# A change to a kernel

A Trainium2 kernel in raw Bass. Each change is traced through the code before it is run; then its result is given, and at the end why.

## The inputs

From the reference program:

~~~python
kernel_name = 'mk_xattn_seq_d4_seqx_r4_88f8f2'
~~~

The reference program's inputs, by name, type and shape:

~~~text
x: float32 [32, 128, 1024]
ctx_4096: float32 [32, 128, 1024]
mask_Bx1x4096_ff1: float32 [32, 1, 1024]
L0_xattn_W_in: float32 [384, 128]
L0_xattn_b_in: float32 [384]
L0_xattn_W_out: float32 [128, 128]
L0_xattn_b_out: float32 [128]
L1_xattn_Wq: float32 [1024, 1024]
L1_xattn_Aq: float32 [1024, 16]
L1_xattn_Bq: float32 [16, 1024]
L1_xattn_Wk: float32 [1024, 256]
L1_xattn_Ak: float32 [1024, 16]
L1_xattn_Bk: float32 [16, 256]
L1_xattn_Wv: float32 [1024, 256]
L1_xattn_Av: float32 [1024, 16]
L1_xattn_Bv: float32 [16, 256]
L1_xattn_Wo: float32 [1024, 1024]
L1_xattn_Ao: float32 [1024, 16]
L1_xattn_Bo: float32 [16, 1024]
L2_xattn_W_in: float32 [384, 128]
L2_xattn_b_in: float32 [384]
L2_xattn_W_out: float32 [128, 128]
L2_xattn_b_out: float32 [128]
L3_xattn_W1: float32 [6, 6]
L3_xattn_g1: float32 [6]
L3_xattn_b1: float32 [6]
L3_xattn_W2: float32 [3, 6]
L3_xattn_g2: float32 [3]
L3_xattn_b2: float32 [3]
L3_xattn_W3: float32 [1, 3]
L3_xattn_g3: float32 [1]
L3_xattn_b3: float32 [1]
~~~

## The kernel

This version passes the check below. Parts that the changes do not touch are left out, as marked.

~~~python
import numpy as np
import concourse.bass as bass
from concourse import mybir
from contextlib import ExitStack
B, C, T = 32, 128, 1024
H0, CHUNK = 8, 64
D0 = C // H0
NH, NKV = 32, 8
HD = T // NH
R = 16
LORA = 32.0 / 16.0
KNN = 30
# ... lines 13 to 28 left out
def program(nc, x_in, ctx_in, mask_in, w_in, b_qkv, w_out, wq, wk, wv, wo, at, bq, bk, bv, bo,
# ... lines 30 to 36 left out
    GR = P
# ... lines 38 to 40 left out
    COLS = PARTS * PCOLS
    CW = 512
    NCH = COLS // CW
    PCH = PCOLS // CW
    stack = ExitStack()
    with stack:
        def sb(name, shape, dt=f32):
            return stack.enter_context(nc.sbuf_tensor(name, shape, dt))
        def sem(name):
            return stack.enter_context(nc.semaphore(name))
# ... lines 51 to 85 left out
        S = [S01[:, n * T:(n + 1) * T] for n in range(2)]
# ... lines 87 to 137 left out
        neg_part = con[96:102, 239:240]
        iota64 = con[:, 243:307]
        xxcol = sb("xxcol", [P, NT])
        mx = [sb(f"mx{n}", [P, 16]) for n in range(2)]
        sm = [sb(f"sm{n}", [P, 16]) for n in range(2)]
        bst = sb("bst", [P, 2, 6])
        mv = sb("mv", [P, 2])
        std = sb("std", [P, 1])
        rstd, drop = sb("rstd", [P, 1]), sb("drop", [P, 1])
        small = sb("small", [P, 20])
        att_mx = mb[:, 0:NB * NT]
        LROWS = [slice(64 * r, 64 * r + R) for r in range(2)]
        loraA = [reg[rows, 0:3072] for rows in LROWS]
        loraO = [kexp[rows, 0:1024] for rows in LROWS]
        loraB = [gat[rows, 0:2560] for rows in LROWS]
        def pb(name, n):
            return stack.enter_context(nc.psum_tensor(name, [P, 512 * n], f32))
        SC = [pb("SCA", 2), pb("SCB", 2)]
        TP = pb("TP", 2)
        PD = pb("PD", 1)
        MISC = pb("MISC", 1)
        w_ld, lora_ps, lora_done, bo_ps, prep_done = (sem(n) for n in (
            "w_ld", "lora_ps", "lora_done", "bo_ps", "prep_done"))
        lora_ld = sem("lora_ld")
        w1_ld = [sem(f"w1_ld{n}") for n in range(4)]
        ctx_ld, x_ld, mask_ld, x3_st, table_st, sph_st = (sem(n) for n in (
            "ctx_ld", "x_ld", "mask_ld", "x3_st", "table_st", "sph_st"))
        idx_read, gather_step, gather_ready, split_ready, split_evac, lo_st, id_st, oh_done, nb_ready, nb_used = (
            sem(n) for n in ("idx_read", "gather_step", "gather_ready", "split_ready", "split_evac", "lo_st", "id_st",
                             "oh_done", "nb_ready", "nb_used"))
        oh_ld = [sem(f"oh_ld{n}") for n in range(NOH)]
        ctxT_ready, xx_ready, pd_ready, q_ready, k_ready, v_ready, v1_ready, hT_ready = (sem(n) for n in (
            "ctxT_ready", "xx_ready", "pd_ready", "q_ready", "k_ready", "v_ready", "v1_ready", "hT_ready"))
        scores_ready, probsT_ready, av_ready, oproj_ready, x3T_ready = (sem(n) for n in (
            "scores_ready", "probsT_ready", "av_ready", "oproj_ready", "x3T_ready"))
        sq_done, xx_evac, ctxT_evac, pd_evac, q_evac, k_evac, v1_evac, hT_evac = (sem(n) for n in (
            "sq_done", "xx_evac", "ctxT_evac", "pd_evac", "q_evac", "k_evac", "v1_evac", "hT_evac"))
        kexp_done, exp_done, et_evac, ot_evac, std_done, tab_done, sqrt_done, atan_done = (sem(n) for n in (
            "kexp_done", "exp_done", "et_evac", "ot_evac", "std_done", "tab_done", "sqrt_done", "atan_done"))
        hm_ready, norm_done, ot_ready = (sem(n) for n in ("hm_ready", "norm_done", "ot_ready"))
        pick_step = sem("pick_step")
        proj_evac, sum_done, blend_step = (sem(n) for n in ("proj_evac", "sum_done", "blend_step"))
        scale_done = sem("scale_done")
        search_step = [sem(f"search_step{n}") for n in range(2)]
        pair_ready, pair_evac, k1_done, res_done, ahead_ld = (sem(n) for n in (
            "pair_ready", "pair_evac", "k1_done", "res_done", "ahead_ld"))
        dve_step, v2_evac, front_done, topk_done, oproj_used, xl_done, var_done = (sem(n) for n in (
            "dve_step", "v2_evac", "front_done", "topk_done", "oproj_used", "xl_done", "var_done"))
        xx_step, xx_parts = sem("xx_step"), sem("xx_parts")
        bias_ready, side_ready = sem("bias_ready"), sem("side_ready")
        own_saved, rel_done, sq_in, atan_in, sph_done, crd_done = (sem(n) for n in (
            "own_saved", "rel_done", "sq_in", "atan_in", "sph_done", "crd_done"))
        rel_step, side_step, turn_step, div_in, div_done = (sem(n) for n in (
            "rel_step", "side_step", "turn_step", "div_in", "div_done"))
# ... lines 192 to 199 stand in the diff
        chunk_ready, wt_done, fin_ready, out_done = (sem(n) for n in (
            "chunk_ready", "wt_done", "fin_ready", "out_done"))
        idl_ld, x3T_ld, x3_ld, out_st = ([sem(f"{w}{n}") for n in range(2)] for w in (
            "idl_ld", "x3T_ld", "x3_ld", "out_st"))
        chan = lambda rows, n, width: arena[0:rows, bass.ds(n * width, width)]
        hstat = reg[:, 0:2 * 6 * NCH].rearrange("p (j n) -> p j n", j=2)
        MK = kexp[:, 0:mlp_k.shape[1]]
        o = 0
        k1 = MK[0:GR, o:o + 5 * 2 * GR].rearrange("p (a n) -> p a n", a=5); o += 5 * 2 * GR
        k2 = MK[0:GR, o:o + 2 * GR].rearrange("p (h n) -> p h n", h=2); o += 2 * GR
        k3 = MK[0:GR, o:o + G]; o += G
        group_mean = MK[0:GR, o:o + GR]; o += GR
        all_mean = MK[0:G, o:o + P]; o += P
        g1, b1, g2, b2, g3, b3 = (MK[:, o + a:o + b] for a, b in ((0, 2), (2, 4), (4, 5), (5, 6), (6, 7), (7, 8)))
        L1w = ET[0:GR, 0:2 * GR]
        act2 = [S[0], S[1], pd[0]]
        att = arena[:, 0:TOTAL]
        att_part = lambda q: att[:, q * GB * PAIRS:(q + 1) * GB * PAIRS]
        def load_part(eng, q):
            for a in range(2):
                eng.dma_start(arena[64 * a:64 * a + HR, q * PCOLS:(q + 1) * PCOLS],
                              sph_dram[q, a, :, :, :, :, :].rearrange("c f g p w -> (c f g) (p w)")).then_inc(part_ld[q], 16)
        LV, HV = 16, 64
        UC = 64
        free = arena[:, B * PAIRS:]
        BD = [free[0:GROWS, n * UC * 64:(n + 1) * UC * 64].rearrange("r (h p j l) -> r h p j l", h=2, p=32, l=LV)
              for n in range(2)]
        WT = [w.rearrange("p (l c j) -> p l c j", l=LV, j=4) for w in (free[:, 8192:12288], reg[:, 0:4096])]
        X3D = [w.rearrange("p (l c) -> p l c", l=LV) for w in (free[:, 12288:14336], kexp[:, :])]
        A1 = [gat[0:GROWS, n * 2048:(n + 1) * 2048].rearrange("r (h p c) -> r h p c", h=2, p=16) for n in range(2)]
        BA = [w[0:GROWS, :].rearrange("r (c l) -> r c l", l=LV) for w in (S01, pd01)]
        ob = [X1[:, :], ET[:, :]]
        x3b = [ctx, X0]
        idl = [ctxT[:, :, :].rearrange("p t c -> p (t c)")[0:GROWS, n * 256:(n + 1) * 256] for n in range(2)]
        Ltmp = ctxT[:, :, :].rearrange("p t c -> p (t c)")[0:GROWS, 512:768]
        Lf = [maskT[0:GROWS, n * 256:(n + 1) * 256] for n in range(2)]
        Hf = [maskT[0:GROWS, 512 + n * 256:768 + n * 256] for n in range(2)]
        attn = [OT[:, n * PAIRS:(n + 1) * PAIRS].rearrange("p (t k) -> p t k", t=NT) for n in range(2)]
        attT = [TP[0:GROWS, n * 512:n * 512 + 256] for n in range(2)]
        FIN = [PD, MISC]
        hmv = small[:, 0:4].rearrange("p (j s) -> p j s", j=2)
        stat, mean, tstd, dev = (small[:, o:o + 2] for o in (4, 6, 8, 10))
        gain, shift = small[:, 12:16], small[:, 16:20]
        def roots(act, i):
            act.wait_ge(sq_in, i + 1)
            nc.scalar.activation(roots_of, roots_of, ACT.Sqrt)
            nc.scalar.activation(hyp, hyp, ACT.Sqrt)
            nc.scalar.activation(rel_x, rel_x, ACT.Abs).then_inc(sqrt_done, 1)
        def angles(act, i):
            act.wait_ge(atan_in, i + 1)
            nc.scalar.activation(sph[:, 1:3, :], sph[:, 1:3, :], ACT.Arctan).then_inc(atan_done, 1)
        BLK = stack.enter_context(nc.Block())
        waited = sem("waited")
        def settle(eng):
            eng.sem_inc(waited, 1)
# ... lines 255 to 261 left out
        def _(sp):
# ... lines 263 to 302 left out
            with sp.Fori(0, NB // 2) as pair:
# ... lines 304 to 319 left out
            for q in range(PARTS):
                sp.wait_ge(l3_seen, (q + 1) * PCH // 2)
# ... lines 322 to 344 left out
            with sp.Fori(0, NB // 2 - 1) as pair:
# ... lines 346 to 356 left out
        def _(pool):
# ... lines 358 to 366 left out
            pool.sem_inc(idx_read, 1)
# ... lines 368 to 397 left out
            def sides(i, part=None):
# ... lines 399 to 421 left out
                if part in (None, 3):
# ... lines 423 to 425 left out
                    pool.sem_inc(sq_in, 1)
            def tangents(i, part=None):
# ... lines 428 to 443 left out
                if part in (None, 1):
# ... lines 445 to 449 left out
                    pool.sem_inc(atan_in, 1)
# ... lines 451 to 480 left out
            pool.sem_inc(sph_done, 1)
# ... lines 482 to 554 left out
            with pool.Fori(0, NB // 2) as pair:
# ... lines 556 to 564 left out
            pool.sem_inc(lh_done, 2)
# ... lines 566 to 581 left out
            with pool.Fori(0, NB // 2) as pair:
# ... lines 583 to 585 left out
        def _(pe):
            mm = nc.tensor.matmul
            pe.wait_ge(lora_ld, 16 * 12)
            for n, (W, kc, w) in enumerate(WCHUNKS):
                if n >= 2:
                    pe.wait_ge(lora_done, n - 1)
                for c in range(0, w, 512):
                    r = c // 512 if w > 512 else n % 2
                    last = mm(SC[n % 2][:, c:min(c + 512, w)], A_OF[r][id(W)][:, kc * P:(kc + 1) * P],
# ... lines 595 to 651 left out
            pe.sem_inc(nb_ready, NOH)
            pe.sem_inc(scores_ready, 1)
            pe.sem_inc(av_ready, 2)
            def rounds(i):
                def keys(s):
# ... lines 657 to 660 left out
                    for h in range(2):
                        last = mm(SC[1][:, h * 512:(h + 1) * 512], WL[s][:, 128:256], ctx[:, h * 512:(h + 1) * 512],
                                  start=True, stop=True)
                    last.then_inc(k_ready, 1)
                def queries(s):
# ... lines 666 to 669 left out
                    for h in range(2):
                        last = mm(SC[0][:, h * 512:(h + 1) * 512], WL[s][:, 0:128], ctx[:, h * 512:(h + 1) * 512],
                                  start=True, stop=True)
                    last.then_inc(q_ready, 1)
                def chunk_values(s):
                    pe.wait_ge(*((proj_evac, i * 2 + 1) if s else (oproj_used, i + 1)))
                    own = WL[s][:, 256:384].rearrange("p (q e d) -> p q e d", e=2, d=D0)
                    for n in range(T // CHUNK):
                        for h in range(2):
                            last = mm(TP[64 * h:64 * h + 64, n * 64:(n + 1) * 64],
                                      ctx[:, n * CHUNK:(n + 1) * CHUNK], own[:, :, h, :], start=True, stop=True)
                    last.then_inc(v_ready, 1)
                def turn_context():
                    pe.wait_ge(v2_evac, i * 2 + 1)
                    for t in range(NT):
                        last = nc.tensor.transpose(TP[:, t * P:(t + 1) * P], ctx[:, t * P:(t + 1) * P], ident)
                    last.then_inc(ctxT_ready, 1)
                def turn_hidden():
                    pe.wait_ge(v2_evac, i * 2 + 2)
                    pe.wait_ge(xl_done, i * 2 + 2)
                    for kc in range(KC):
                        last = nc.tensor.transpose(TP[:, kc * P:(kc + 1) * P], X1[:, kc * P:(kc + 1) * P], ident)
                    last.then_inc(hT_ready, 1)
                def full_keys():
                    pe.wait_ge(ctxT_evac, i + 1)
                    pe.wait_ge(et_evac, i * 24 + 12)
                    for c in range(2):
                        for kc in range(KC):
                            last = mm(SC[1][:, c * P:(c + 1) * P], Wk[:, kc, c * P:(c + 1) * P], ctxT[:, kc, :],
                                      start=(kc == 0), stop=(kc == KC - 1))
                    last.then_inc(k_ready, 1)
                def full_values():
                    pe.wait_ge(ctxT_evac, i + 1)
                    pe.wait_ge(et_evac, i * 24 + 12)
                    for kc in range(KC):
                        last = mm(SC[1][:, 512:768], ctxT[:, kc, :], Wv[:, kc, :], start=(kc == 0), stop=(kc == KC - 1))
# ... lines 706 to 714 left out
                def scores(s, g):
                    pe.wait_ge(et_evac, i * 24 + 8 * s + 2 * g + 2)
                    if s == 2:
# ... lines 718 to 720 left out
                        for b in range(2):
                            c = 2 * g + b
                            for half in range(2):
                                rows, o = slice(64 * half, 64 * half + 64), half * 512 + b * 256
                                last = mm(SC[g % 2][:, o:o + 256], q1[rows, c * P:(c + 1) * P],
# ... lines 726 to 736 left out
                    bias = mbias[:, g * 128:(g + 1) * 128].rearrange("p (b k) -> p b k", b=2)
                    for half in range(2):
                        mm(SC[g % 2][:, half * 512:(half + 1) * 512], side[:, :],
                           bias.unsqueeze(2).broadcast_to([6, 2, 4, CHUNK]), start=True, stop=False)
                    wide = kexp[:, (g % 2) * T:(g % 2 + 1) * T].rearrange("p (h t) -> p h t", h=4)
                    for j in range(4):
                        for half in range(2):
                            k = j ^ half
                            c, o, rows = 4 * g + k, half * 512 + (j // 2) * 256, slice(64 * half, 64 * half + 64)
                            last = mm(SC[g % 2][64 * (k % 2):64 * (k % 2) + 64, o:o + 256],
# ... lines 747 to 750 left out
                def turn_probs(s, h):
                    pe.wait_ge(exp_done, i * 24 + 8 * s + h + 1)
                    for j in range(4):
                        o = h % 2 * 512 + j * P
                        last = nc.tensor.transpose(SC[h // 2 % 2][:, o:o + P], S[h // 2 % 2][:, o:o + P], ident)
                    last.then_inc(probsT_ready, 1)
                def weigh(s, h):
# ... lines 758 to 770 left out
                    for b in range(2):
                        if s == 2:
                            c = 2 * g + b
                            for j in (2 * bank, 2 * bank + 1):
                                o = bank * 512 + b * 256 + j % 2 * P
                                d = base + (4 * b + j) * (HD + 1)
                                last = mm(TP[:, d:d + HD + 1], ET[:, o:o + P],
                                          V1[:, c // 4 * 4 + j, :], start=True, stop=True)
                            continue
                        for pair in (2 * bank, 2 * bank + 1):
                            for half in range(2):
                                o = bank * 512 + b * 256 + pair % 2 * P + 64 * half
                                d = base + (4 * b + pair) * 2 * VW
                                last = mm(TP[64 * half:64 * half + 64, d:d + 2 * VW],
# ... lines 785 to 788 left out
                def outputs(n):
                    pe.wait_ge(norm_done, i * 12 + n + 1)
                    for b in range(2):
                        o = n % 2 * 512 + b * P
                        last = nc.tensor.transpose(TP[:, o:o + P], on[n % 2][:, b * P:(b + 1) * P], ident)
                    last.then_inc(ot_ready, 1)
                def project(s):
                    pe.wait_ge(ot_evac, i * 12 + 4 * s + 4)
                    for h in range(2):
                        last = mm(TP[:, h * 512:(h + 1) * 512], WL[s][:, 384:512], OT[:, h * 512:(h + 1) * 512],
                                  start=True, stop=True)
                    last.then_inc(oproj_ready, 1)
                def project_full(h):
                    pe.wait_ge(ot_evac, i * 12 + 12)
                    pe.wait_ge(et_evac, i * 24 + 26)
                    for c in range(KC):
                        last = mm(SC[0][:, h * 512:(h + 1) * 512], OT[:, c * P:(c + 1) * P],
# ... lines 806 to 903 left out
                turn_probs(2, 2)
                turn_probs(2, 3)
                weigh(2, 0)
                weigh(2, 1)
                weigh(2, 2)
                turn_probs(2, 4)
                weigh(2, 3)
                scores(2, 3)
                outputs(8)
                outputs(9)
                distance(i, 7, 1, (pd_evac, i * 16 + 15))
                fill(i, 10, MISC)
                turn_probs(2, 5)
                turn_probs(2, 6)
                norms(i + 1, 0, (pd_evac, i * 16 + 16))
                turn_probs(2, 7)
                weigh(2, 4)
                weigh(2, 5)
                weigh(2, 6)
                weigh(2, 7)
                norms(i + 1, 1, (xx_evac, i * 3 + 4))
                fill(i, 11, MISC)
                outputs(10)
                outputs(11)
                norms(i + 1, 2, (xx_evac, i * 3 + 5))
                project_full(0)
                project_full(1)
                distance(i + 1, 0, 0, (xx_evac, i * 3 + 6))
                distance(i + 1, 0, 1, (pd_evac, i * 16 + 17))
            with pe.Fori(0, NB // 2) as pair:
                for u in range(2):
                    rounds(pair * 2 + u)
            pe.wait_ge(pd_evac, NB * 16 + 2)
            x3_half(NB, 0)
            x3_half(NB, 1, (tab_done, NB * 2 + 1))
            split(NB)
            pe.wait_ge(split_evac, NB + 1)
            pe.wait_ge(tab_done, NB * 2 + 2)
            def first_layer(n, u):
                for h in range(2):
                    for a in range(2):
                        rows, o = slice(64 * a, 64 * a + HR), 64 * a
                        last = mm(SC[u][o:o + 64, h * CW:(h + 1) * CW], L1w[rows, h * GR + 64 * a:h * GR + 64 * a + 64],
                                  arena[rows, n * CW:(n + 1) * CW], start=True, stop=True)
                last.then_inc(l1_ready, 1)
            pe.wait_ge(coef_done, 1)
            pe.wait_ge(part_ld[0], 32)
            for n in range(PCH):
                if n >= AHEAD:
                    fill(NB, n - AHEAD, (MISC, PD)[(n - AHEAD) % 2], 1)
                pe.wait_ge(l1_seen, n + 1)
                first_layer(n, n % 2)
            for n in range(PCH - AHEAD, GROUPS):
                fill(NB, n, (MISC, PD)[n % 2], 1)
            def second_layer(n, u):
                pe.wait_ge(h1_done, n + 1)
                pe.wait_ge(h2_done, n + 1)
                for h in range(2):
                    for a in range(2):
                        rows = slice(64 * a, 64 * a + HR)
                        last = mm(TP[64 * a:64 * a + 64, u * CW:(u + 1) * CW], k2[rows, h, 64 * a:64 * a + 64],
                                  S[u][rows, h * CW:(h + 1) * CW], start=(h == 0), stop=(h == 1))
                last.then_inc(l2_ready, 1)
            def norm_sums(l):
                for n in range(2):
                    pe.wait_ge(stat_in, 2 * l + n + 1)
                    if l < 2:
                        w = 2 - l
                        mm(PD[0:GR, 0:w], group_mean, stat[0:GR, 0:w], start=True, stop=True).then_inc(stat_ps, 1)
                    else:
                        mm(PD[:, 0:1], all_mean, stat[0:G, 0:1], start=True, stop=True).then_inc(stat_ps, 1)
            pe.sem_inc(l2_ready, 2)
            pe.sem_inc(l3_ready, 3)
            for q in range(1, PARTS):
                pe.wait_ge(part_ld[q], 32)
                for n in range(q * PCH, (q + 1) * PCH):
                    pe.wait_ge(l1_seen, n + 1)
                    first_layer(n, n % 2)
            norm_sums(0)
            pe.wait_ge(coef_done, 2)
            first_layer(0, 0)
            for n in range(NCH - 1):
                pe.wait_ge(h1_lin, n + 2)
                first_layer(n + 1, (n + 1) % 2)
                second_layer(n, n % 2)
            second_layer(NCH - 1, 1)
            norm_sums(1)
            with pe.Fori(0, PARTS) as i:
                for u in range(PCH // 2):
                    n = i * (PCH // 2) + u
                    pe.wait_ge(a2_done, n + 1)
                    pe.wait_ge(h3_done, n + 1)
                    for h in range(2):
                        last = mm(SC[u % 2][0:G, h * CW:(h + 1) * CW], k3, act2[u % 3][0:GR, h * CW:(h + 1) * CW],
                                  start=True, stop=True)
                    last.then_inc(l3_ready, 1)
            norm_sums(2)
            def transposes(i, par):
                pe.wait_ge(attn_done, i + 1)
                pe.wait_ge(ba_done, i * 2 + 2)
                for half in range(2):
                    last = nc.tensor.transpose(attT[par][:, half * P:(half + 1) * P],
                                               attn[par][:, 4 * half:4 * half + 4, :].rearrange("p t k -> p (t k)"), ident)
                last.then_inc(attT_ready, 1)
            def chunk(i, c):
                v = c // 2
                pe.wait_ge(a_done, i * 8 + c + 17)
                if c % 2 == 0:
                    pe.wait_ge(bd_done, i * 4 + v + 5)
                pe.wait_ge(wt_done, i * 8 + c + 1)
                settle(pe)
                for p in range(16):
                    for h in range(2):
                        last = mm(SC[c % 2][64 * h:64 * h + 64, p * 64:(p + 1) * 64], A1[c % 2][:, h, p, :],
# ... lines 1018 to 1059 left out
            pe.sem_inc(attT_ready, 2)
            pe.sem_inc(chunk_ready, 4)
            pe.sem_inc(fin_ready, 4)
# ... lines 1063 to 1065 left out
            with pe.Fori(0, (NB - 4) // 4) as four:
# ... lines 1067 to 1071 left out
        def _(act):
            A = nc.scalar.activation
            act.wait_ge(w_ld, N_WLD)
            for n in range(2):
                A(bqs[:, n:n + 1], bL[:, n, 0:1], ACT.Copy, scale=0.25)
            act.dma_start(ctx[:, :], ctx_in[0, :, :]).then_inc(ctx_ld, 16)
            def norms(b, part, reused=True):
# ... lines 1079 to 1081 left out
                if part < 2:
                    A(xxrow[0:96, part * 512:(part + 1) * 512], PD[0:96, :], ACT.Copy, scale=-0.5).then_inc(xx_evac, 1)
                else:
                    A(xxcol[:, :], PD[:, 0:NT], ACT.Copy).then_inc(xx_evac, 1)
                    act.wait_ge(xx_evac, b * 3 + 3)
            def distance(b, t, h, reused=True):
# ... lines 1088 to 1090 left out
                A(pd[t % 2][:, h * 512:(h + 1) * 512], PD[:, :], ACT.Identity,
                  bias=xxcol[:, t:t + 1], scale=2.0).then_inc(pd_evac, 1)
            def split_evacuate(i):
                act.wait_ge(split_ready, i + 1)
                A(loT[:, :], MISC[0:GROWS, 0:256], ACT.Copy)
                A(idT[:, :], MISC[0:GROWS, 256:512], ACT.Copy).then_inc(split_evac, 1)
            act.wait_ge(ctx_ld, 16)
            A(X0[:, :], ctx[:, :], ACT.Square).then_inc(sq_done, 1)
# ... lines 1099 to 1102 left out
            def x3_half(i, h):
                act.wait_ge(x3T_ready, i * 2 + h + 1)
                A(hT_flat[:, h * 512:(h + 1) * 512], PD[:, :], ACT.Copy).then_inc(tab_done, 1)
            act.sem_inc(et_evac, 4)
            def rounds(i):
                def key_evacuate(s):
# ... lines 1109 to 1111 left out
                    A(kT, SC[1][:, :], ACT.Identity, bias=bL[:, s, 1:2]).then_inc(k_evac, 1)
                    act.wait_ge(k_evac, i * 3 + 2 * s + 1)
                def query_evacuate(s):
# ... lines 1115 to 1117 left out
                    A(q_sb, SC[0][:, :], ACT.Identity, bias=bqs[:, s:s + 1], scale=0.25).then_inc(q_evac, 1)
                def value_evacuate(s):
                    act.wait_ge(v_ready, i * 2 + s + 1)
                    for h in range(2):
                        rows = slice(64 * h, 64 * h + 64)
                        last = A(V2[rows, :, h, 0:D0], TP[rows, :].rearrange("p (c d) -> p c d", d=D0), ACT.Copy)
                    last.then_inc(v2_evac, 1)
                def expand(s, g):
                    act.wait_ge(scores_ready, i * 24 + 1 + max(0, 8 * s + 2 * g - 2))
                    for h in range(4):
                        o = (g % 2) * T + h * 256
                        last = A(kexp[:, o:o + 256], kT[:, g * 256:(g + 1) * 256], ACT.Copy, scale=headmask[:, h:h + 1])
                    last.then_inc(kexp_done, 1)
                def context_evacuate():
# ... lines 1132 to 1134 left out
                    A(ctxT[:, :, :].rearrange("p t c -> p (t c)"), TP[:, :], ACT.Copy).then_inc(ctxT_evac, 1)
                def hidden_evacuate():
                    act.wait_ge(table_st, i * 16 + 16)
                    act.wait_ge(hT_ready, i + 1)
                    A(hT_flat, TP[:, :], ACT.Copy).then_inc(hT_evac, 1)
                def full_key_evacuate():
                    act.wait_ge(k_ready, i * 3 + 2)
                    A(k1_plain, SC[1][:, 0:256], ACT.Copy).then_inc(k_evac, 1)
                    act.wait_ge(k_evac, i * 3 + 2)
                def full_value_evacuate():
                    act.wait_ge(v1_ready, i + 1)
                    A(V1[:, :, 0:HD], SC[1][:, 512:768].rearrange("p (h d) -> p h d", d=HD), ACT.Copy).then_inc(v1_evac, 1)
                def expand_full():
                    act.wait_ge(scores_ready, i * 24 + 15)
                    halves = kexp[:, 0:512].rearrange("p (c j t) -> p c j t", c=2, j=2)
                    for j in range(2):
                        last = A(halves[:, :, j, :], k1_plain.rearrange("p (c t) -> p c t", c=2), ACT.Copy,
                                 scale=pairmask[:, j:j + 1])
                    last.then_inc(k1_done, 1)
                def pair_evacuate(pair):
                    act.wait_ge(pair_ready, i * 4 + pair + 1)
                    A(q1[:, pair * 256:(pair + 1) * 256], PD[:, 0:256], ACT.Copy,
                      scale=float(HD) ** -0.5).then_inc(pair_evac, 1)
                def exponentials(s, h):
                    keys, g, half = (P if s == 2 else CHUNK), h // 2 % 2, h % 2
                    act.wait_ge(front_done, i * 12 + 4 * s + h // 2 + 1)
                    for r in range(half * 512 // keys, (half + 1) * 512 // keys):
                        last = A(S[g][:, r * keys:(r + 1) * keys], SC[g][:, r * keys:(r + 1) * keys],
                                 ACT.Exp, bias=mx[g][:, r:r + 1])
                    last.then_inc(exp_done, 1)
                def evict(s, h):
# ... lines 1166 to 1168 left out
                    A(ET[:, o:o + 512], SC[h // 2 % 2][:, o:o + 512], ACT.Copy).then_inc(et_evac, 1)
                def output(n):
                    act.wait_ge(ot_ready, i * 12 + n + 1)
                    A(OT[:, n % 4 * 256:(n % 4 + 1) * 256], TP[:, n % 2 * 512:n % 2 * 512 + 256],
                      ACT.Copy).then_inc(ot_evac, 1)
                def pick(n):
                    act.wait_ge(nb_ready, i * GROUPS + n + NOH + 1)
                    act.wait_ge(crd_done, i * GROUPS + n + 1)
                    A(prod[:, :, :, :].rearrange("p k t c -> p (k t c)"), MISC[:, 0:6 * OHROWS * NT],
                      ACT.Copy).then_inc(nb_used, 1)
                def square():
                    act.wait_ge(ahead_ld, i * 16 + 16)
                    act.wait_ge(res_done, i + 2)
                    A(X0[:, :], hT_flat, ACT.Square).then_inc(sq_done, 1)
                def deviation(n):
                    act.wait_ge(var_done, i * 2 + n + 1)
                    A(std[:, :], mv[:, 1:2], ACT.Sqrt, bias=eps).then_inc(std_done, 1)
                def apply(n, y):
                    act.wait_ge(scale_done, i * 2 + n + 1)
                    A(y[:, :], y[:, :], ACT.Identity, bias=drop[:, :], scale=rstd[:, :]).then_inc(xl_done, 1)
                def project_evacuate(s, y):
                    act.wait_ge(oproj_ready, i * 3 + s + 1)
                    A(y[:, :], TP[:, :], ACT.Identity, bias=bof[:, s:s + 1]).then_inc(proj_evac, 1)
# ... lines 1192 to 1296 left out
                exponentials(1, 7)
                exponentials(2, 0)
                exponentials(2, 1)
                distance(i, 6, 0)
                evict(1, 6)
                pick(8)
                evict(1, 7)
                evict(2, 0)
                evict(2, 1)
                output(6)
                output(7)
                distance(i, 6, 1)
                exponentials(2, 2)
                project_evacuate(1, X0)
                exponentials(2, 3)
                exponentials(2, 4)
                exponentials(2, 5)
                evict(2, 2)
                evict(2, 3)
                evict(2, 4)
                pick(9)
                distance(i, 7, 0)
                output(8)
                square()
                distance(i, 7, 1)
                exponentials(2, 6)
                exponentials(2, 7)
                output(9)
                evict(2, 5)
                pick(10)
                evict(2, 6)
                load_context()
                evict(2, 7)
                norms(i + 1, 0)
                norms(i + 1, 1)
                angles(act, i)
                output(10)
                output(11)
                pick(11)
                norms(i + 1, 2)
                distance(i + 1, 0, 0)
                deviation(1)
                distance(i + 1, 0, 1)
                apply(1, X0)
            with act.Fori(0, NB // 2) as pair:
                for u in range(2):
                    rounds(pair * 2 + u)
            act.wait_ge(xl_done, NB * 2 + 1)
            act.dma_start(x3_dram[NB - 1, :, :], X0[:, :]).then_inc(x3_st, 16)
            for h in range(2):
                x3_half(NB, h)
            act.wait_ge(tab_done, NB * 2 + 2)
            act.dma_start(table_dram[NB - 1, :, :].rearrange("(t p) r -> p t r", p=P), tab).then_inc(table_st, 16)
            split_evacuate(NB)
            for b in (NB, NB + 1):
# ... lines 1352 to 1357 stand in the diff
                w = 2 if l == 0 else 1
# ... lines 1359 to 1373 stand in the diff
                settle(act)
                A(act2[u % 3][0:GR, :], chan(GR, n, 2 * CW), ACT.Identity,
                  scale=gain[0:GR, 2:3], bias=shift[0:GR, 2:3]).then_inc(a2_lin, 1)
            def logits(n, u):
                act.wait_ge(l3_ready, n + 4)
                settle(act)
                A(chan(G, n, 2 * CW), SC[u % 2][0:G, :], ACT.Copy).then_inc(h3_done, 1)
            def third_part(first, last):
                for u in range(PCH // 2):
                    if not last or u + 2 < PCH // 2:
                        second_norm(first + u + 2, u + 2)
                    logits(first + u, u)
            for n in range(2):
                second_norm(n, n)
            if PARTS > 1:
                with act.Fori(0, PARTS - 1) as i:
                    third_part(i * (PCH // 2), False)
            third_part((PARTS - 1) * (PCH // 2), True)
            norm_root(2, P)
            act.wait_ge(att_ld, 16 * PIECES * PARTS)
            for q in range(PARTS):
                A(att_part(q), att_part(q), ACT.Identity, scale=gain[:, 3:4], bias=shift[:, 3:4]).then_inc(att_lin, 1)
            def exponentials(q):
                act.wait_ge(att_in, q + 1)
                A(att_part(q), att_part(q), ACT.Exp).then_inc(att_exp, 1)
            for q in range(PARTS):
                exponentials(q)
            def blocks(i, v, part):
                half, w = v // 2, v % 2
                if part == 0:
                    act.wait_ge(ba_done, i * 2 + half + 5)
                    act.wait_ge(chunk_ready, i * 8 + 2 * v + 2)
                src = BA[half].rearrange("r (h p) l -> r h p l", h=2)[:, :, 32 * w:32 * w + 32, :]
                for j in (2 * part, 2 * part + 1):
                    last = A(BD[v % 2][:, :, :, j, :], src, ACT.Copy, scale=blockmask[0:GROWS, j:j + 1])
                if part:
                    last.then_inc(bd_done, 1)
            def columns(i, c):
                half = c // 4
                act.wait_ge(chunk_ready, i * 8 + c + 5)
                if c % 4 == 0:
                    act.wait_ge(fin_ready, i * 2 + half + 3)
                A(WT[half][:, :, c % 4 * 16:c % 4 * 16 + 16, :].rearrange("p l c j -> p l (c j)"),
                  SC[c % 2][:, :].rearrange("p (n l) -> p l n", l=LV), ACT.Copy).then_inc(wt_done, 1)
            def aggregate(i, last=False):
                for v in (1, 2):
                    blocks(i, v, 0)
                    blocks(i, v, 1)
                    columns(i, 2 * v - 2)
                    columns(i, 2 * v - 1)
                blocks(i, 3, 0)
                columns(i, 4)
                blocks(i, 3, 1)
                columns(i, 5)
                if not last:
# ... lines 1429 to 1432 left out
            act.sem_inc(bd_done, 4)
            act.sem_inc(wt_done, 2)
            blocks(0, 0, 0)
            blocks(0, 0, 1)
            with act.Fori(0, NB // 4 - 1) as four:
# ... lines 1438 to 1443 left out
        def _(dve):
            V = nc.vector
            dve.sem_inc(nb_used, 1)
            dve.sem_inc(topk_done, 1)
            dve.sem_inc(oproj_used, 1)
            dve.sem_inc(xl_done, 1)
            dve.sem_inc(bias_ready, 1)
            dve.sem_inc(res_done, 1)
            V.memset(V1[:, :, HD:HD + 1], 1.0)
            for n, (W, kc, w) in enumerate(WCHUNKS):
# ... lines 1454 to 1456 left out
                V.scalar_tensor_tensor(W[:, kc, :], SC[n % 2][:, 0:w], LORA, W[:, kc, :],
# ... lines 1458 to 1491 left out
            def rounds(i):
# ... lines 1493 to 1523 left out
                def front(s, g):
# ... lines 1525 to 1527 left out
                    V.reduce_max(mx[g % 2][:, 0:rows], SC[g % 2][:, :].rearrange("p (r k) -> p r k", k=keys), AX.X,
                                 negate=True).then_inc(front_done, 1)
                def normalise(n):
# ... lines 1531 to 1535 left out
                    got = TP[:, n % 2 * 512:n % 2 * 512 + rows * (width + 1)].rearrange("p (r d) -> p r d", d=width + 1)
# ... lines 1537 to 1540 left out
                def full_residual():
# ... lines 1542 to 1544 left out
                    step(V.tensor_tensor(X0[:, :], SC[0][:, :], X1[:, :], ALU.add))
                    dve.sem_inc(oproj_used, 1)
                def moments(y):
                    if y is X1:
                        dve.wait_ge(sum_done, i + 1)
                    for h in range(2):
                        last = V.bn_stats(bst[:, h, :], y[:, h * 512:(h + 1) * 512])
# ... lines 1552 to 1595 left out
                divide(i)
                search(3, 7, 8)
                onehot(i, 7)
                onehot(i, 8)
                search(4, 0, 2)
                search(3, 8, 9)
                search(4, 2, 3)
                front(1, 2)
                search(4, 3, 6)
                normalise(4)
                search(4, 6, 7)
                search(3, 9, 11)
                search(4, 7, 9)
                front(1, 3)
                normalise(5)
                onehot(i, 9)
                search(4, 9, 11)
                onehot(i, 10)
                front(2, 0)
                search(5, 0, 4)
                normalise(6)
                normalise(7)
                search(5, 4, 6)
                onehot(i, 11)
                front(2, 1)
                front(2, 2)
                search(5, 6, 9)
                search(6, 0, 1)
                search(5, 9, 10)
                normalise(8)
                search(5, 10, 11)
                normalise(9)
                front(2, 3)
                search(6, 1, 4)
                search(7, 0, 3)
                normalise(10)
                normalise(11)
                search(7, 3, 5)
                search(6, 4, 6)
                search(7, 5, 9)
                search(6, 6, 7)
                search(7, 9, 10)
                search(6, 7, 11)
                search(7, 10, 11)
                full_residual()
                moments(X0)
                scaled(1)
                assert chain[0] == DVE_STEPS, chain[0]
            with dve.Fori(0, NB // 2) as pair:
                for u in range(2):
                    rounds(pair * 2 + u)
            tail = [0]
            def step_tail(ins):
                tail[0] += 1
                ins.then_inc(dve_step, 1)
# ... lines 1651 to 1657 stand in the diff
            step(V.tensor_tensor(k1[:, 2, :], k1[:, 2, :], k1[:, 4, :], ALU.add))
            step(V.scalar_tensor_tensor(L1w, k1[:, 2, :], -1.0 / 3.0, L1w, ALU.mult, ALU.add))
            dve.sem_inc(coef_done, 1)
            def stats(n, u):
                dve.wait_ge(l1_ready, n + 1)
                settle(dve)
                for h in range(2):
                    last = V.bn_stats(hstat[0:GR, h, bass.ds(n * 6, 6)], SC[u][0:GR, h * CW:(h + 1) * CW])
                last.then_inc(l1_seen, 1)
            def first_stats(lo, hi):
                with dve.Fori(lo, hi) as i:
                    for u in range(2):
                        stats(i * 2 + u, u)
            for n in range(AHEAD):
                stats(n, n % 2)
            onehot(NB, 0)
            for n in range(GROUPS):
                if n + 1 < GROUPS:
                    onehot(NB, n + 1)
                consume(NB, n, (MISC, PD)[n % 2])
                if n == 6:
                    divide(NB)
                if n + AHEAD < PCH:
                    stats(n + AHEAD, n % 2)
            for q in range(1, PARTS):
                first_stats(q * PCH // 2, (q + 1) * PCH // 2)
                if q == 1:
                    divide(NB + 1)
            def batch_norm(l, rows, out_rows, g, b):
                w, o = ((2, 0), (1, 2), (1, 3))[l]
                settle(dve)
                for j in range(w):
                    last = V.bn_aggr(hmv[0:rows, j, :], hstat[0:rows, j, :])
                step(last)
                step(V.tensor_copy(stat[0:rows, 0:w], hmv[0:rows, 0:w, 0]))
                dve.sem_inc(stat_in, 1)
                dve.wait_ge(stat_ps, 2 * l + 1)
                step(V.tensor_copy(mean[0:out_rows, 0:w], PD[0:out_rows, 0:w]))
                step(V.tensor_tensor(dev[0:rows, 0:w], hmv[0:rows, 0:w, 0], mean[0:rows, 0:w], ALU.subtract))
                step(V.tensor_tensor(dev[0:rows, 0:w], dev[0:rows, 0:w], dev[0:rows, 0:w], ALU.mult))
                step(V.tensor_tensor(stat[0:rows, 0:w], dev[0:rows, 0:w], hmv[0:rows, 0:w, 1], ALU.add))
                dve.sem_inc(stat_in, 1)
                dve.wait_ge(tstd_done, l + 1)
                gain_l, shift_l = gain[0:out_rows, o:o + w], shift[0:out_rows, o:o + w]
                step(V.reciprocal(gain_l, tstd[0:out_rows, 0:w]))
                step(V.tensor_tensor(gain_l, gain_l, g[0:out_rows, :], ALU.mult))
                step(V.tensor_tensor(dev[0:out_rows, 0:w], gain_l, mean[0:out_rows, 0:w], ALU.mult))
                step(V.tensor_tensor(shift_l, b[0:out_rows, :], dev[0:out_rows, 0:w], ALU.subtract))
                dve.sem_inc(coef_done, 1)
            dve.wait_ge(l1_seen, NCH + 2)
            batch_norm(0, GR, GR, g1, b1)
            def leaky(buf, n, lin, done):
# ... lines 1710 to 1729 stand in the diff
                settle(dve)
                for h in range(2):
                    last = V.bn_stats(hstat[0:G, 0, bass.ds(n * 12 + h * 6, 6)], chan(G, n * 2 + h, CW))
                last.then_inc(l3_seen, 1)
            def third_part(first, last):
                for u in range(PCH // 2):
                    if not last or u + 2 < PCH // 2:
                        leaky(act2[(u + 2) % 3], first + u + 3, a2_lin, a2_done)
                    third_stats(first + u)
            for n in range(2):
                leaky(act2[n], n + 1, a2_lin, a2_done)
            if PARTS > 1:
                with dve.Fori(0, PARTS - 1) as i:
                    third_part(i * (PCH // 2), False)
            third_part((PARTS - 1) * (PCH // 2), True)
            dve.wait_ge(l3_seen, NCH // 2)
            batch_norm(2, G, P, g3, b3)
            rows = GB * NT
            parts = [(att_part(q).rearrange("p (r k) -> p r k", k=KNN), att_mx[:, q * rows:(q + 1) * rows])
                     for q in range(PARTS)]
            def shifted(q):
                a, m = parts[q]
                dve.wait_ge(att_lin, q + 1)
                step(V.scalar_tensor_tensor(a, a, 0.2, a, ALU.mult, ALU.max))
                step(V.reduce_max(m, a, AX.X))
                V.tensor_tensor(a, a, m.unsqueeze(2).broadcast_to([P, rows, KNN]), ALU.subtract).then_inc(att_in, 1)
            for q in range(PARTS):
                shifted(q)
            for q in range(PARTS):
                a, m = parts[q]
                dve.wait_ge(att_exp, q + 1)
                step(V.reduce_sum(m, a, AX.X))
                step(V.reciprocal(m, m))
            def normalise(i, par):
                dve.wait_ge(attT_ready, i + 1)
                settle(dve)
                V.tensor_tensor(attn[par], att[:, bass.ds(i * PAIRS, PAIRS)].rearrange("p (t k) -> p t k", k=KNN),
                                att_mx[:, bass.ds(i * NT, NT)].unsqueeze(2).broadcast_to([P, NT, KNN]),
                                ALU.mult).then_inc(attn_done, 1)
            def weights(i, par, half):
                if half == 0:
                    dve.wait_ge(lh_done, i + 3)
                    dve.wait_ge(attT_ready, i + 3)
                dve.wait_ge(bd_done, i * 4 + 2 * half + 2)
                settle(dve)
                cols = slice(half * P, (half + 1) * P)
                for l in range(LV):
                    last = V.scalar_tensor_tensor(BA[half][:, :, l], Lf[par][:, cols], float(l), attT[par][:, cols],
                                                  ALU.is_equal, ALU.mult)
                last.then_inc(ba_done, 1)
            def onehots(i, par, c):
                half, part = c // 4, c % 4
                dve.wait_ge(chunk_ready, i * 8 + c + 3)
                settle(dve)
# ... lines 1784 to 1815 left out
            dve.sem_inc(a_done, 16)
            dve.sem_inc(ba_done, 4)
            dve.sem_inc(out_done, 2)
            for n in range(2):
                dve.sem_inc(out_st[n], 16)
# ... lines 1821 to 1824 left out
            with dve.Fori(0, (NB - 4) // 4) as four:
# ... lines 1826 to 1882 left out
def layout(d):
# ... lines 1884 to 1886 left out
    bias = np.stack([np.concatenate([g(f"L{l}_xattn_b_in").reshape(3, C), g(f"L{l}_xattn_b_out").reshape(1, C)])
                     for l in (0, 2)])
    return {
        "x": t(g("x")), "ctx": t(g("ctx_4096")), "mask": t(g("mask_Bx1x4096_ff1")),
        "w_in": t(np.stack([g(f"L{l}_xattn_W_in").T for l in (0, 2)])),
        "b_qkv": t(bias.transpose(2, 0, 1)),
# ... lines 1893 to 1910 left out
~~~

## The check

Each version is built for the chip and then run in the instruction-level simulator with its race detector on. The run must end, and the outputs must be finite and agree with the reference within bounds. A version can fail by a data race, a semaphore race, a deadlock, NaN or inf, wrong values, a read of memory that it has not written, or a refusal by the build. The simulator fills memory that was never written with NaN and refuses most reads of bytes that still belong to an earlier tile. The race detector takes semaphore waits and drains, with what follows from them, as order. Queue order serves between TensorE's matmuls and transposes, except in the row-tile case below; on another engine it does not order a compute instruction's write after an earlier compute instruction's read, whatever the distance. It also counts as data races, when nothing orders them, two engines on one PSUM bank and 32-partition quadrant, reads included; two matmuls from different row tiles of one tiling mode into one bank and quadrant; and two Pool instructions in which different Q7 cores both read or both write the same 16 partitions, the cores being counted from each operand's start partition. A wait on an engine's compute instruction covers its earlier compute instructions. Most reads of SBUF or PSUM bytes last written under another tensor's name are refused, padding included.

## Change 1, to the kernel above

~~~diff
--- before.py
+++ after.py
@@ -192,8 +192,8 @@
         part_ld = [sem(f"part_ld{q}") for q in range(PARTS)]
         mlp_ld, stat_in, stat_ps, tstd_done, coef_done, h3_st, att_ld, att_lin, att_in, att_exp = (sem(n) for n in (
             "mlp_ld", "stat_in", "stat_ps", "tstd_done", "coef_done", "h3_st", "att_ld", "att_lin", "att_in", "att_exp"))
-        l1_ready, l1_seen, h1_lin, h1_done, l2_ready, h2_done, a2_lin, a2_done, l3_ready, l3_seen, h3_done = (
-            sem(n) for n in ("l1_ready", "l1_seen", "h1_lin", "h1_done", "l2_ready", "h2_done", "a2_lin", "a2_done",
+        l1_ready, l1_seen, h1_lin, h1_done, l2_ready, h2_done, h2_seen, a2_lin, a2_done, l3_ready, l3_seen, h3_done = (
+            sem(n) for n in ("l1_ready", "l1_seen", "h1_lin", "h1_done", "l2_ready", "h2_done", "h2_seen", "a2_lin", "a2_done",
                              "l3_ready", "l3_seen", "h3_done"))
         lh_step, lh_done, attn_done, attT_ready, ba_done, bd_done, a_done = (sem(n) for n in (
             "lh_step", "lh_done", "attn_done", "attT_ready", "ba_done", "bd_done", "a_done"))
@@ -1352,6 +1352,7 @@
                 roots(act, b)
                 angles(act, b)
             act.sem_inc(h1_lin, 2)
+            act.sem_inc(h2_done, 2)
             act.sem_inc(h3_done, 2)
             def norm_root(l, rows):
                 act.wait_ge(stat_ps, 2 * l + 2)
@@ -1359,15 +1360,27 @@
                 A(tstd[0:rows, 0:w], PD[0:rows, 0:w], ACT.Sqrt, bias=eps[0:rows, :]).then_inc(tstd_done, 1)
                 act.wait_ge(coef_done, l + 2)
             norm_root(0, GR)
-            with act.Fori(0, NCH // 2) as i:
+            def first_norm(n, u):
+                act.wait_ge(l1_ready, n + NCH + 1)
+                act.wait_ge(l2_ready, n + 1)
+                settle(act)
+                for h in range(2):
+                    last = A(S[u][0:GR, h * CW:(h + 1) * CW], SC[u][0:GR, h * CW:(h + 1) * CW], ACT.Identity,
+                             scale=gain[0:GR, h:h + 1], bias=shift[0:GR, h:h + 1])
+                last.then_inc(h1_lin, 1)
+            def second_keep(n, u):
+                act.wait_ge(l2_ready, n + 3)
+                settle(act)
+                A(chan(GR, n, CW), TP[0:GR, u * CW:(u + 1) * CW], ACT.Copy).then_inc(h2_done, 1)
+            first_norm(0, 0)
+            first_norm(1, 1)
+            with act.Fori(0, NCH // 2 - 1) as i:
                 for u in range(2):
-                    n = i * 2 + u
-                    act.wait_ge(l1_ready, n + NCH + 1)
-                    act.wait_ge(l2_ready, n + 1)
-                    for h in range(2):
-                        last = A(S[u][0:GR, h * CW:(h + 1) * CW], SC[u][0:GR, h * CW:(h + 1) * CW], ACT.Identity,
-                                 scale=gain[0:GR, h:h + 1], bias=shift[0:GR, h:h + 1])
-                    last.then_inc(h1_lin, 1)
+                    second_keep(i * 2 + u, u)
+                    first_norm(i * 2 + 2 + u, u)
+            second_keep(NCH - 2, 0)
+            second_keep(NCH - 1, 1)
+            act.wait_ge(h2_done, NCH + 2)
             norm_root(1, GR)
             def second_norm(n, u):
                 act.wait_ge(l3_ready, n + 1)
@@ -1651,7 +1664,6 @@
                 dve.wait_ge(dve_step, NB * DVE_STEPS + tail[0])
             step = step_tail
             dve.sem_inc(l1_seen, 2)
-            dve.sem_inc(h2_done, 2)
             dve.wait_ge(mlp_ld, 16)
             V.tensor_tensor(L1w, k1[:, 0, :], k1[:, 1, :], ALU.add)
             step(V.tensor_tensor(k1[:, 2, :], k1[:, 2, :], k1[:, 3, :], ALU.add))
@@ -1710,20 +1722,19 @@
                 s = buf[0:GR, :]
                 dve.wait_ge(lin, n)
                 V.scalar_tensor_tensor(s, s, 0.2, s, ALU.mult, ALU.max).then_inc(done, 1)
-            def second_stats(n, u):
-                dve.wait_ge(l2_ready, n + 3)
+            def second_stats(n):
+                dve.wait_ge(h2_done, n + 3)
                 settle(dve)
-                V.bn_stats(hstat[0:GR, 0, bass.ds(n * 6, 6)], TP[0:GR, u * CW:(u + 1) * CW])
-                V.tensor_copy(chan(GR, n, CW), TP[0:GR, u * CW:(u + 1) * CW]).then_inc(h2_done, 1)
+                V.bn_stats(hstat[0:GR, 0, bass.ds(n * 6, 6)], chan(GR, n, CW)).then_inc(h2_seen, 1)
             leaky(S[0], 3, h1_lin, h1_done)
+            leaky(S[1], 4, h1_lin, h1_done)
             with dve.Fori(0, NCH // 2 - 1) as i:
                 for u in range(2):
-                    leaky(S[1 - u], i * 2 + u + 4, h1_lin, h1_done)
-                    second_stats(i * 2 + u, u)
-            leaky(S[1], NCH + 2, h1_lin, h1_done)
-            second_stats(NCH - 2, 0)
-            second_stats(NCH - 1, 1)
-            dve.wait_ge(h2_done, NCH + 2)
+                    leaky(S[u], i * 2 + u + 5, h1_lin, h1_done)
+                    second_stats(i * 2 + u)
+            second_stats(NCH - 2)
+            second_stats(NCH - 1)
+            dve.wait_ge(h2_seen, NCH)
             batch_norm(1, GR, GR, g2, b2)
             def third_stats(n):
                 dve.wait_ge(h3_done, n + 3)
~~~

### Trace

1. The hunks in order.
 - The semaphore tuple gains `h2_seen`.
 - ACT now does `act.sem_inc(h2_done, 2)`.
 - The ACT layer loop becomes `first_norm` (reads SC[u], writes S[u], increments `h1_lin`) and `second_keep` (reads TP half u, writes `chan(GR, n, CW)` in the arena, increments `h2_done`). It ends with `act.wait_ge(h2_done, NCH + 2)`.
 - DVE loses `dve.sem_inc(h2_done, 2)`.
 - DVE `second_stats` now reads the arena and increments `h2_seen`. The leaky order shifts by one trip, and the last wait is on `h2_seen`.

2. Semaphore tuple. The names and strings both place `h2_seen` between `h2_done` and `a2_lin`, so the unpacking stays aligned at twelve. The printed declarations come to roughly 135 plus `NOH` and `PARTS`. The Trainium skill gives 256 per NeuronCore, of which some are reserved; one more is likely no concern on what is printed.

3. Seeding of `h2_done`. Its waits are PE's `pe.wait_ge(h2_done, n + 1)`, DVE's `n + 3` and ACT's final one. With the seed of 2, PE trips 0 and 1 pass. All increments now come from ACT, in the order seed, keep 0, keep 1 and so on, so value n+3 means keep n alone. Could the lost DVE seed have ordered earlier DVE reads of TP before `second_layer(0)`? PE also waits on `coef_done` at 2 and `h1_done` at 1, both raised by DVE afterwards, so those reads stay covered. ACT's earlier TP reads precede its `h1_lin` increments, and the leaky behind `h1_done` waits on those. Closed.

4. First trips by hand. `h1_lin` starts at 2, `l2_ready` at 2, `h2_done` at 2.
 - PE: `first_layer(0)` makes `l1_ready` NCH+1. Trip n=0 waits `h1_lin` >= 2, true, then runs `first_layer(1)` into SC[1], then `second_layer(0)` waits `h1_done` >= 1.
 - ACT: `first_norm(0,0)` waits NCH+1 and `l2_ready` 1, giving `h1_lin` 3. `first_norm(1,1)` waits NCH+2 and `l2_ready` 2, giving 4. `second_keep(0)` waits `l2_ready` 3.
 - DVE: `leaky(S[0], 3)` gives `h1_done` 1, `leaky(S[1], 4)` gives 2, then `leaky(S[0], 5)` waits.
 - PE's `second_layer(0)` raises `l2_ready` to 3. Trip n=1 waits `h1_lin` >= 3, runs `first_layer(2)` into SC[0], then `second_layer(1)`, which needs `h1_done` 2 and `h2_done` 2.
 - ACT keeps 0 (`h2_done` 3), then `first_norm(2,0)` needs `l1_ready` NCH+3 and `l2_ready` 3, both available, giving `h1_lin` 5. DVE leaks S[0] to `h1_done` 3 and `second_stats(0)` passes at `h2_done` 3.
 No cycle appears in the start.

5. Does the new ACT order block at a middle trip n? `second_keep(n)` needs `second_layer(n)`, which needs leaky n, hence `first_norm(n)`, issued before it on ACT, and `h2_done` n+1, which is keep n-2, also earlier. PE reaches `second_layer(n)` only after `first_layer(n+1)`, which waits `h1_lin` n+2, that is `first_norm(n-1)`, earlier again. On DVE, leaky n is preceded by `second_stats(n-3)`, which needs keep n-3, earlier. Every dependency points back, so no deadlock.

6. Last trips. The ACT loop has i up to NCH/2-2: keeps to NCH-3, `first_norm` to NCH-1. Keeps NCH-2 and NCH-1 follow, waiting `l2_ready` NCH+1 and NCH+2; PE issues NCH `second_layer` calls on top of 2, so NCH+2 is reached. The last DVE leaky in the loop waits (NCH-4)+1+5 = NCH+2, matching the last `h1_lin`, and its buffer S[1] matches odd chunk NCH-1. `second_stats` runs NCH times, so `h2_seen` reaches NCH. Counts agree.

7. PSUM banks. SC[u] is written by `first_layer(n+2)` only after `h1_lin` >= n+3, which is `first_norm(n)` complete; then-inc on its second half covers the first. TP half u is one bank (512 fp32). `second_layer(n+2)` waits `h2_done` n+3, completion of the ACT read. PE filling the other TP half meets a different bank. DVE no longer reads TP here at all, so the former VectorE reads drop out. The Trainium skill makes any two engines on one bank and quadrant a collision; none remains.

8. S[u] reuse. `first_norm(n+2)` overwrites S[u] last written by leaky n and read by `second_layer(n)`. Its wait `l2_ready` >= n+3 covers the matmul, and the matmul's `h1_done` wait covers the leaky. Queue order on ACT is not needed. Closed.

9. The arena. Keep n overwrites `arena[:, n*CW:(n+1)*CW]`, the moving operand of `first_layer(n)`. That matmul precedes `second_layer(n)` on PE, whose completion `l2_ready` n+3 signals; MATMULs complete in order by the Trainium skill. `first_layer(n+2)` may be reading at the same time, but different columns. DVE's `bn_stats` reads the slice after `h2_done` n+3, under the same tensor; GR is P, so every row read was written. One SBUF tensor input with a 512-element run is the form `third_stats` already uses. The arena dtype line is left out; a narrower type would only round the stats to the values that are actually normalised.

10. Later readers and writers. `second_norm` reads on ACT what ACT wrote: is a same-engine read after write ordered? `act.wait_ge(h2_done, NCH + 2)` precedes `norm_root(1, GR)`, so all keeps are complete. Its write into S[0], S[1] follows `l2_ready` NCH+2. `logits` overwrites arena slices read by DVE stats: ACT has waited `coef_done` >= 3 in `norm_root(1)`, which DVE raises after `dve.wait_ge(h2_seen, NCH)`. Ordered.

11. `hstat`. Layer-2 `bn_stats` overwrites columns read by layer-1 `bn_aggr`; that read ended in `step(last)`, which waits. `batch_norm(1)` reads after `h2_seen` NCH, completions of all `bn_stats`. The removed `h2_done` wait on DVE is replaced fully. The removed `tensor_copy` leaves nothing else waiting on DVE for TP.

12. `gain` and `shift` in `first_norm` are columns 0:2, written before `coef_done` 2, awaited in `norm_root(0, GR)`. Columns 2:3 are rewritten only in `batch_norm(1)`. `settle(act)` only increments `waited`, which no printed line waits on. Later PE transposes into TP wait `attn_done`, which follows `att_exp` from ACT, after all keeps.

13. Forecast: no fault met. The riskiest new access is ACT's write into the arena chunk that PE used as an operand and DVE then reads. `act.wait_ge(l2_ready, n + 3)` and `dve.wait_ge(h2_done, n + 3)` close it on both sides. The remaining doubt lies in lines left out, such as the arena's declaration. A pass is expected.

Verdict before the run: it passes the check (chance of passing: 92 in 100).

### Result

The version passed the check. It also gave the right result on a Trainium2 chip.

## Why change 1 passed

A near version failed with a data race:

~~~text
PsumBankConflict: PSUM bank conflict (core 0): DVE READ(TP) and the earlier Activation READ(TP) both use PSUM bank 4, partitions 0-31, and nothing orders them: the earlier instruction is Activation instruction #9533 and engine DVE is only synchronized with Activation instructions through #9532.
Prior Instruction I-11498 : ACT Activation out=[dt.float32@arena_set:R[Activation_tmp_11496][[25088, 128], [1, 512]]] in=[dt.float32@TP_set:[[1024, 128], [1, 512]], 0, 1, 0] func=ActivationFunctionType.Copy  update:S[h2_done]++1
Current Instruction I-13790 : DVE BNStats out=[dt.float32@reg_set:R[DVE_tmp_13795][[5512, 128], [1, 6]]] in=[dt.float32@TP_set:[[1024, 128], [1, 512]]]  update:S[h2_seen]++1
~~~

From that version to this one:

~~~diff
--- before.py
+++ after.py
@@ -959,5 +959,4 @@
                 pe.wait_ge(h1_done, n + 1)
                 pe.wait_ge(h2_done, n + 1)
-                pe.wait_ge(h2_seen, n + 1)
                 for h in range(2):
                     for a in range(2):
@@ -1666,5 +1665,4 @@
             step = step_tail
             dve.sem_inc(l1_seen, 2)
-            dve.sem_inc(h2_seen, 2)
             dve.wait_ge(mlp_ld, 16)
             V.tensor_tensor(L1w, k1[:, 0, :], k1[:, 1, :], ALU.add)
@@ -1725,17 +1723,17 @@
                 dve.wait_ge(lin, n)
                 V.scalar_tensor_tensor(s, s, 0.2, s, ALU.mult, ALU.max).then_inc(done, 1)
-            def second_stats(n, u):
-                dve.wait_ge(l2_ready, n + 3)
+            def second_stats(n):
+                dve.wait_ge(h2_done, n + 3)
                 settle(dve)
-                V.bn_stats(hstat[0:GR, 0, bass.ds(n * 6, 6)], TP[0:GR, u * CW:(u + 1) * CW]).then_inc(h2_seen, 1)
+                V.bn_stats(hstat[0:GR, 0, bass.ds(n * 6, 6)], chan(GR, n, CW)).then_inc(h2_seen, 1)
             leaky(S[0], 3, h1_lin, h1_done)
+            leaky(S[1], 4, h1_lin, h1_done)
             with dve.Fori(0, NCH // 2 - 1) as i:
                 for u in range(2):
-                    leaky(S[1 - u], i * 2 + u + 4, h1_lin, h1_done)
-                    second_stats(i * 2 + u, u)
-            leaky(S[1], NCH + 2, h1_lin, h1_done)
-            second_stats(NCH - 2, 0)
-            second_stats(NCH - 1, 1)
-            dve.wait_ge(h2_seen, NCH + 2)
+                    leaky(S[u], i * 2 + u + 5, h1_lin, h1_done)
+                    second_stats(i * 2 + u)
+            second_stats(NCH - 2)
+            second_stats(NCH - 1)
+            dve.wait_ge(h2_seen, NCH)
             batch_norm(1, GR, GR, g2, b2)
             def third_stats(n):
~~~

The place most easily broken is the PSUM bank behind TP half `u`. ACT now evacuates it with `A(chan(GR, n, CW), TP[0:GR, u * CW:(u + 1) * CW], ACT.Copy).then_inc(h2_done, 1)`, so any DVE read of the same half would be a second engine on that bank. In this version DVE's `second_stats` takes `chan(GR, n, CW)` from the arena, after `dve.wait_ge(h2_done, n + 3)`. With the seed of 2, that value means keep n has completed. ACT is then the only engine reading that layer's result from TP, and PE rewrites a half only after `pe.wait_ge(h2_done, n + 1)`.

The near version shows what this prevents. Its DVE `bn_stats` read TP after only `dve.wait_ge(l2_ready, n + 3)`, the same matmul count on which ACT's copy waits, so the two reads were unordered. The message names the pair: ACT's Copy from TP, which updates `h2_done`, and DVE's BNStats from TP, which updates `h2_seen`, both in bank 4, partitions 0-31. The deciding rule, stated by the check and the Trainium skill's PSUM page, is that two engines on one bank and quadrant collide, reads included. On trn2 that page reports errors and wrong data for ScalarE-read against VectorE-read.

The trace in hindsight. The forecast was right. Step 7 decided it: DVE "no longer reads TP here at all", which is the difference from the near version; steps 3 and 9 close the `h2_done` counts and the arena hand-over. The trip counts in steps 4 to 6 recount correctly.

Step 9 took GR as P from the printed `GR = P` and left the arena's dtype open, since its declaration is left out; the near version's message prints `dt.float32@arena_set`, which settles that. Step 2 gave only a rough semaphore count because `NOH` and `PARTS` are not printed; the build's acceptance settles it.

To carry over. When a PSUM evacuation moves to another engine, check that no second engine still reads that bank on the same producer semaphore; have it read the SBUF copy after the evacuation's own semaphore.
